# A change to a kernel

A Trainium2 kernel in Tile for eight cores. Each change is traced through the code before it is run; then its result is given, and at the end why.

## The inputs

From the reference program:

~~~python
kernel_name = 'mk_sandwich_d1_jaxref_r8_e312d3'
~~~

The reference program's inputs, by name, type and shape, before any split over the cores:

~~~text
L0_attn_x: bfloat16 [16, 256, 128]
L0_attn_W_qkv: bfloat16 [128, 384]
L0_attn_b_qkv: bfloat16 [384]
L0_attn_W_out: bfloat16 [128, 128]
L0_attn_b_out: bfloat16 [128]
L0_ffn_Wfc_s: bfloat16 [128, 512]
L0_ffn_bfc_s: bfloat16 [512]
L0_ffn_Wproj_s: bfloat16 [512, 128]
L0_ffn_bproj_s: bfloat16 [128]
L0_ffn_Wr: bfloat16 [128, 8]
L0_ffn_Wfc: bfloat16 [8, 128, 512]
L0_ffn_bfc: bfloat16 [8, 512]
L0_ffn_Wproj: bfloat16 [8, 512, 128]
L0_ffn_bproj: bfloat16 [8, 128]
~~~

## The kernel

This version passes the check below. Parts that the changes do not touch are left out, as marked.

~~~python
import math
import concourse.bass as bass
import concourse.tile as tile
from concourse import mybir
from concourse.kernels.custom_comms.operand import get_peer_info
from concourse.libnrt import PhysicalAddress, logical_to_physical_core_id
F32 = mybir.dt.float32
F16 = mybir.dt.float16
BF16 = mybir.dt.bfloat16
U32 = mybir.dt.uint32
ALU = mybir.AluOpType
ACT = mybir.ActivationFunctionType
P = 128
D = 128
NB = 2
NT = 4
H = 16
NE = 8
C = 4
HID = C * P
SCALE = 8 ** -0.5
CH = 64
EPS_HI = 134 * 2.0 ** -27
def input_shard_spec():
    return {"L0_attn_x": (("core_a", "core_b", "hbm"), None, None)}
def kernel(tc, ins, outs):
    nc = tc.nc
    out = outs[0]
    x = ins["L0_attn_x"]
    with (
        tc.sbuf_pool(name="const", bufs=1) as cp,
        tc.sbuf_pool(name="wts", bufs=1) as wp,
        tc.sbuf_pool(name="act", bufs=1) as ap,
        tc.sbuf_pool(name="work", bufs=3) as wk,
        tc.psum_pool(name="ph", bufs=2) as ph,
        tc.psum_pool(name="pa", bufs=2) as pa,
        tc.psum_pool(name="py", bufs=2) as py,
    ):
        nc.scalar.preload_act_table_set("natural_log_exp_and_others")
        x_sb = ap.tile([P, NB, 2, D], BF16, name="x_sb")
        xr = x[:, :, :].rearrange("b (p j) d -> b p j d", j=2)
        wqkv = wp.tile([P, 3 * D], BF16, name="wqkv")
        brow = wp.tile([P, 3 * D], BF16, name="brow")
        borow = wp.tile([P, D], BF16, name="borow")
        nc.sync.dma_start(out=x_sb[:, 0, :, :], in_=xr[0])
        nc.scalar.dma_start(out=wqkv[:], in_=ins["L0_attn_W_qkv"][:, :])
        nc.sync.dma_start(out=x_sb[:, 1, :, :], in_=xr[1])
        def zero(t, eng=None):
            (eng or nc.vector).memset(t.bitcast(F32), 0.0)
        onesr = cp.tile([P, P], F16, name="onesr")
# ... lines 51 to 53 left out
        epsd = cp.tile([P, H * 2], BF16, name="epsd")
# ... lines 55 to 57 left out
        ident = cp.tile([P, P], F16, name="ident")
        zero(ident[:])
        zero(brow[:])
        hblk = cp.tile([P, H], F32, name="hblk")
        nc.vector.memset(hblk[:], 1.0)
        mask01 = cp.tile([P, CH], F16, name="mask01")
        nc.vector.memset(mask01[:], 1.0)
        negm = cp.tile([P, 8, CH], BF16, name="negm")
        zero(negm[:])
        zero(borow[:])
        zrow = cp.tile([1, HID], BF16, name="zrow")
        zero(zrow[:])
        nc.scalar.dma_start(out=brow[0:1, :], in_=ins["L0_attn_b_qkv"][None, :])
        wout = wp.tile([P, D], BF16, name="wout")
        nc.sync.dma_start(out=wout[:], in_=ins["L0_attn_W_out"][:, :])
        nc.sync.dma_start(out=borow[0:1, :], in_=ins["L0_attn_b_out"][None, :])
        wrr = wp.tile([P, 2, NE], BF16, name="wrr")
        nc.sync.dma_start(out=wrr[:, 0, :], in_=ins["L0_ffn_Wr"][:, :])
        nc.sync.dma_start(out=wrr[:, 1, :], in_=ins["L0_ffn_Wr"][P - 1:P, :].broadcast_to([P, NE]))
        wraw = wp.tile([P, 9, HID], BF16, name="wraw")
        wlast = wp.tile([P, 9, HID], BF16, name="wlast")
        wfc = [wp.tile([P, HID], F16, name=f"wfc{e}") for e in range(9)]
        wpj = wp.tile([P, 9, C, D], BF16, name="wpj")
        bpj = wp.tile([P, D], BF16, name="bpj")
        zero(bpj[:])
        L = P - 1
# ... lines 84 to 100 left out
        epsc = cp.tile([P, 1], F32, name="epsc")
        nc.vector.memset(epsc[:], 1e-5)
        lnc = cp.tile([P, 1], F32, name="lnc")
# ... lines 104 to 116 left out
        hsel = cp.tile([P, 4], F32, name="hsel")
        identb = cp.tile([P, P], BF16, name="identb")
        vflat = [ap.tile([P, 2 * H * 2 * 9], F16, name=f"vblk{b}") for b in range(NB)]
# ... lines 120 to 124 left out
        iota8 = cp.tile([P, NE], F32, name="iota8")
        nc.gpsimd.iota(iota8[:], pattern=[[1, NE]], base=0, channel_multiplier=0,
                       allow_small_or_imprecise_dtypes=True)
        pm = cp.tile([P, 2, 2], F32, name="pm")
        nc.gpsimd.memset(pm[:, 0, :], 0.5)
        nc.gpsimd.memset(pm[:, 1, :], -0.5)
        neghalf = cp.tile([P, NT], F32, name="neghalf")
        nc.gpsimd.memset(neghalf[:], -0.5)
        gate = [ap.tile([P, 2, 9], F32, name=f"gate{b}") for b in range(NB)]
        gh = [ap.tile([P, 2, P], F16, name=f"gh{b}") for b in range(NB)]
# ... lines 135 to 137 left out
        def rsqrt_pool(dst, var):
            ve = wk.tile([P, 2], F32, name="ve")
            n = var.shape[1]
            nc.vector.tensor_scalar(out=ve[:, 0:n], in0=var, scalar1=1e-5, scalar2=None, op0=ALU.add)
            nc.gpsimd.tensor_tensor(out=dst, in0=ve[:, 0:n], in1=neghalf[:, 0:n], op=ALU.pow)
        def rsqrt_act(dst, var):
            n = var.shape[1]
            lnv = wk.tile([P, 2], F32, name="lnv")
            nc.scalar.activation(lnv[:, 0:n], var, ACT.Ln, bias=epsc[:])
            nc.scalar.activation(dst, lnv[:, 0:n], ACT.Exp, scale=-0.5)
        wqs = cp.tile([P, D], F16, name="wqs")
        bqs = cp.tile([P, D], F16, name="bqs")
        def scale_wq():
            nc.vector.tensor_scalar(out=wqs[:], in0=wqkv[:, 0:D], scalar1=SCALE, scalar2=None, op0=ALU.mult)
        def scale_bq():
            nc.vector.tensor_scalar(out=bqs[:], in0=brow[:, 0:D], scalar1=SCALE, scalar2=None, op0=ALU.mult)
        x1 = [[ap.tile([P, D], F32, name=f"x1_{b}{i}") for i in range(2)] for b in range(NB)]
        xf = [[ap.tile([P, D], F16, name=f"xf{b}{i}") for i in range(2)] for b in range(NB)]
        for b in range(NB):
            for i in range(2):
                nc.vector.memset(xf[b][i][:, D - 1:D], 1.0)
        xfT = [ap.tile([P, 2 * P], F16, name=f"xfT{b}") for b in range(NB)]
        acc = [[ap.tile([P, D], F32, name=f"acc{b}{i}") for i in range(2)] for b in range(NB)]
        out0 = ap.tile([P, 2, D], BF16, name="out0")
        out1 = ap.tile([P, 2, D], BF16, name="out1")
        wr = wp.tile([P, NE], F16, name="wr")
        S = [dict() for _ in range(NB)]
        def gather(cc, sem, dst, src):
            for arm in tc.SwitchCoreId([mybir.EngineType.Pool]):
                rank = arm.logical % 8
                first = arm.logical - rank
                at = [PhysicalAddress.from_phys(logical_to_physical_core_id(first + r, arm.node_id_4), node_id=arm.node_id_4)
                      for r in range(8)]
                if rank == 0:
                    cc.wait_entry_barrier(synchronizes=[dst[:]])
                    arrivals = sum(bin(get_peer_info(at[r], at[0]).peer_dma_mask).count("1") for r in range(1, 8))
                    cc.wait_inc(sem, arrivals, acquire=[dst[:]])
                else:
                    to = get_peer_info(at[rank], at[0])
                    cc.remote_dma(dst[:, rank, :], src, remote_sem=sem, pid=to.peer_pid, routing_id=to.peer_routing_id,
                                  dma_engine_mask=to.peer_dma_mask)
        hgs = {}
        ones2 = onesr[:].unsqueeze(1).broadcast_to([P, 2, P])
        def warm(n, pool, tag):
            w = pool.tile([P, 4, P], F32, name=tag)
            for _ in range(n):
                nc.tensor.matmul(w[:], lhsT=onesr[:], rhs=onesr[:].unsqueeze(1).broadcast_to([P, 4, P]), start=True, stop=True)
        def warm_s(b, n):
            for _ in range(n):
                nc.tensor.matmul(S[b]["ko"][:, 288:512], lhsT=onesr[:], rhs=ones2[:, :, 0:112], start=False, stop=True, skip_group_check=True)
        def warm_o(b, n):
            for _ in range(n):
                nc.tensor.matmul(S[b]["ko"][:, 0:256], lhsT=onesr[:], rhs=ones2, start=True, stop=True, skip_group_check=True)
        def ln1_bn(b, i):
            if i == 0:
                S[b]["mv"] = wk.tile([P, 2, 2], F32, name="mv")
                S[b]["rs"] = wk.tile([P, 2], F32, name="rs")
                S[b]["st1"] = [wk.tile([P, 6], F32, name="st", bufs=8) for _ in range(2)]
            nc.vector.bn_stats(out=S[b]["st1"][i][:], in_=x_sb[:, b, i, :])
        def ln1_fin(b):
            for i in range(2):
                nc.vector.bn_aggr(out=S[b]["mv"][:, i, :], in_=S[b]["st1"][i][:])
            rsqrt_act(S[b]["rs"][:], S[b]["mv"][:, :, 1])
        def ln1_apply(b):
            mv, rs = S[b]["mv"], S[b]["rs"]
            xn = wk.tile([P, 2, D], F16, name="xn", bufs=2)
            if b == 0:
                S[1]["tp2"] = S[0]["tp2"] = pa.tile([P, NB, 2, P], F16, name="a")
            tp = S[b]["tp2"][:, b, :, :]
            for i in range(2):
                nc.vector.tensor_scalar(out=xn[:, i, :], in0=x_sb[:, b, i, :], scalar1=mv[:, i, 0:1], scalar2=rs[:, i:i + 1],
                                        op0=ALU.subtract, op1=ALU.mult)
                nc.tensor.transpose(tp[:, i, :], xn[:, i, :], ident[:])
            S[b]["tp"] = tp
        def xnt(b, copy):
            xnT = wk.tile([P, 256], F16, name="xnT", bufs=2)
            copy(xnT[:].rearrange("k (p j) -> k j p", j=2), S[b]["tp"])
            S[b]["xnT"] = xnT
        def q_bias(b, q_ps, k_ps, one_bank):
            nc.tensor.matmul(k_ps, lhsT=brow[:, D:2 * D], rhs=ones2, start=True, stop=False, skip_group_check=True)
            nc.tensor.matmul(q_ps, lhsT=bqs[:], rhs=ones2, start=not one_bank, stop=False, skip_group_check=True)
            S[b]["qk"] = [q_ps, k_ps]
        def v_bias(b, v_ps):
            nc.tensor.matmul(v_ps[:], lhsT=onesr[:], rhs=brow[:, 2 * D:3 * D].unsqueeze(1).broadcast_to([P, 2, D]),
                             start=True, stop=False, skip_group_check=True)
            S[b]["v"] = v_ps
        def qk(b):
            xnT, qk_ps = S[b]["xnT"], S[b]["qk"]
            nc.tensor.matmul(qk_ps[0], lhsT=wqs[:], rhs=xnT[:], start=False, stop=True, skip_group_check=True)
            nc.tensor.matmul(qk_ps[1], lhsT=wqkv[:, D:2 * D], rhs=xnT[:], start=False, stop=True, skip_group_check=True)
        def expj(b, j):
            ee = wk.tile([P, 256], F16, name="eej", bufs=2)
            nc.scalar.activation(ee[:], S[b]["qk"][j], ACT.Exp)
            S[b].setdefault("ee", {})[j] = ee[:]
        def expf(b, both):
            ee = wk.tile([P, 2, 256], F16, name="ee", bufs=1)
            nc.scalar.activation(ee[:], both, ACT.Exp)
            S[b]["ee"] = [ee[:, j, :] for j in range(2)]
            S[b]["eef"] = ee[:]
        def vmm(b):
            xnT, v_ps = S[b]["xnT"], S[b]["v"]
            for i in range(2):
                nc.tensor.matmul(v_ps[:, i, :], lhsT=xnT[:, i * P:(i + 1) * P], rhs=wqkv[:, 2 * D:3 * D],
                                 start=False, stop=True, skip_group_check=True)
        def vev(b, c, copy):
            sl = slice(c * CH, (c + 1) * CH)
            copy(vblk[b][sl, :, :, c, 0:8], S[b]["v"][sl, :, :].rearrange("p i (h e) -> p i h e", h=H))
        def ee_min(ee):
            nc.vector.tensor_scalar(out=ee, in0=ee, scalar1=1.0, scalar2=1e-4, op0=ALU.min, op1=ALU.add)
        def feat(b, j):
            nm = "qk"[j] + "T"
            dst = ap.tile([P, 256], F16, name=f"{nm}{b}")
            S[b][nm] = dst
            nc.vector.scalar_tensor_tensor(out=dst[:], in0=S[b]["qk"][j], scalar=1.0001, in1=S[b]["ee"][j],
                                           op0=ALU.add, op1=ALU.max)
        def qx_new(b):
            S[b]["qx"] = ap.tile([P, 4, 256], F16, name=f"qx{b}")
        def qxa(b, j):
            nc.scalar.activation(S[b]["qx"][:, j, :], S[b]["qT"][:], ACT.Copy, scale=hsel[:, j:j + 1])
        def qxv(b, j, eng=None):
            (eng or nc.vector).tensor_scalar(out=S[b]["qx"][:, j, :], in0=S[b]["qT"][:], scalar1=hsel[:, j:j + 1], scalar2=None, op0=ALU.mult)
        def kt(b, pool, tag):
            ko = pool.tile([P, 512], F32, name=tag)
            S[b]["ko"] = ko
            S[b]["o"] = ko[:, 0:288].rearrange("p (h c e) -> p h c e", h=H, c=2)
            ktp = ko[:, 384:512].bitcast(F16).rearrange("p (i n) -> p i n", i=2)
            for i in range(2):
                nc.tensor.transpose(ktp[:, i, :], S[b]["kT"][:, i * P:(i + 1) * P], ident[:])
            S[b]["ktp"] = ktp
        def ktev(b):
            ktok = ap.tile([P, 2, P], F16, name=f"ktok{b}")
            nc.vector.tensor_copy(ktok[:], S[b]["ktp"])
            S[b]["ktok"] = ktok
        def sc_new(b):
            s0 = ph.tile([P, 2, 2, 4, CH], F32, name="h")
            s1 = ph.tile([P, 2, 2, 4, CH], F32, name="h")
            at = [s0[:, 0, :, :, :], s0[:, 1, :, :, :], s1[:, 0, :, :, :], s1[:, 1, :, :, :]]
            S[b]["s"] = {r: at[n] for n, r in enumerate(((0, 1, 2, 3), (1, 2, 3, 0))[b])}
            S[b]["PT"] = [wk.tile([P, 2, 4, CH], F16, name=f"PT{r}", bufs=2) for r in range(4)]
        def sc_mask(b, rs=(2, 3, 1)):
            for r in rs:
                nc.tensor.matmul(S[b]["s"][r], lhsT=identb[:], rhs=negm[:], start=True, stop=False, skip_group_check=True)
# ... lines 280 to 289 left out
        def relu_r(b, r):
            nc.scalar.activation(S[b]["PT"][r][:], S[b]["s"][r], ACT.Relu)
        def relu_i(b, r, i):
            nc.scalar.activation(S[b]["PT"][r][:, i, :, :], S[b]["s"][r][:, i, :, :], ACT.Relu)
        def maskv(b):
            nc.vector.tensor_tensor(out=S[b]["PT"][0][:], in0=S[b]["s"][0],
                                    in1=mask01[:].unsqueeze(1).unsqueeze(1).broadcast_to([P, 2, 4, CH]), op=ALU.mult)
        def states(b):
            ktok = S[b]["ktok"]
            st_ps = py.tile([P, 3, H, 9], F32, name="y")
            plan = [(0, 0, 0), (1, 0, 0), (2, 0, 0), (2, 1, 0), (1, 0, 1), (2, 0, 1)]
            for n, (g, i, c) in enumerate(plan):
                sl = slice(0, CH) if c == 0 else slice(0, P)
                nc.tensor.matmul(st_ps[:, g, :, :], lhsT=ktok[sl, i, :], rhs=vblk[b][sl, i, :, c, :],
                                 start=(n == 0), stop=(n == len(plan) - 1), skip_group_check=True)
            S[b]["st"] = st_ps
        def stm(b):
            t = wk.tile([P, 3, H, 9], F16, name="stm")
            nc.vector.tensor_tensor(out=t[:], in0=S[b]["st"][:],
                                    in1=hblk[:].unsqueeze(1).unsqueeze(3).broadcast_to([P, 3, H, 9]), op=ALU.mult)
            S[b]["stm"] = t
        def ao(b, groups):
            PT, o_ps = S[b]["PT"], S[b]["o"]
            for r in groups:
                for h in range(4):
                    for i in range(2):
                        nc.tensor.matmul(o_ps[i * CH:(i + 1) * CH, 4 * r + h, :, :], lhsT=PT[r][:, i, h, :],
                                         rhs=vblk[b][:, i, 4 * r + h, :, :], start=False, stop=False, skip_group_check=True)
        def ao_eps(b):
            nc.tensor.matmul(S[b]["o"][:, :, :, 8], lhsT=onesr[:], rhs=epsd[:].rearrange("p (h c) -> p h c", c=2), start=True,
                             stop=False, skip_group_check=True)
        def ao_states(b):
            qT, st, o_ps = S[b]["qT"], S[b]["stm"], S[b]["o"]
            for i in range(2):
                for c in range(2):
                    g = 2 * i + c
                    if g == 0:
                        continue
                    nc.tensor.matmul(o_ps[i * CH:(i + 1) * CH, :, c, :], lhsT=qT[:, g * CH:(g + 1) * CH], rhs=st[:, g - 1, :, :],
                                     start=False, stop=(c == 1), skip_group_check=True)
        def nrm1(b):
            S[b]["rec"] = wk.tile([P, H, 2], F32, name="rec")
            nc.vector.reciprocal(out=S[b]["rec"][:], in_=S[b]["o"][:, :, :, 8])
        def nrm2(b):
            o_sb = wk.tile([P, 2, H, 8], F16, name="o_sb")
            nc.vector.tensor_tensor(out=o_sb[:].rearrange("p c h e -> p h c e"), in0=S[b]["o"][:, :, :, 0:8],
                                    in1=S[b]["rec"][:].unsqueeze(3).broadcast_to([P, H, 2, 8]), op=ALU.mult)
            S[b]["osb"] = o_sb
        def tpo(b):
            o_sb = S[b]["osb"]
            tp = S[b]["ktp"]
            for c in range(2):
                nc.tensor.transpose(tp[:, c, :], o_sb[:, c, :, :].rearrange("p h e -> p (h e)"), ident[:])
            S[b]["tpo"] = tp
        def yp_bias(b):
            y_ps = pa.tile([P, 2, D], F32, name="a")
            nc.tensor.matmul(y_ps[:], lhsT=onesr[:], rhs=borow[:].unsqueeze(1).broadcast_to([P, 2, D]), start=True, stop=False,
                             skip_group_check=True)
            S[b]["yp"] = y_ps
        def ot(b, copy):
            oT = wk.tile([P, 2, 2, CH], F16, name="oT")
            copy(oT[:].rearrange("p i c q -> p c i q"), S[b]["tpo"].rearrange("p c (i q) -> p c i q", i=2))
            S[b]["oT"] = oT
        def wo(b):
            oT, y_ps = S[b]["oT"], S[b]["yp"]
            oTj = oT[:].rearrange("p i c q -> p (i c q)").rearrange("p (n j) -> p j n", j=2)
            for i in range(2):
                nc.tensor.matmul(y_ps[:, i, :], lhsT=oTj[:, i, :], rhs=wout[:], start=False, stop=True, skip_group_check=True)
        def pair(b, m, r):
            mv = wk.tile([P, 2, 2], F32, name="mvp", bufs=4)
            rs = wk.tile([P, 2], F32, name="rsp", bufs=4)
            S[b][m] = [mv[:, i, :] for i in range(2)]
            S[b][m + "t"] = mv
            S[b][r] = [rs[:, i:i + 1] for i in range(2)]
            S[b][r + "t"] = rs
            return mv, rs
        lnp = {}
        def ln_bn(b, m, i, src):
            if i == 0:
                lnp[b, m] = [wk.tile([P, 6], F32, name="st", bufs=8) for _ in range(2)]
            nc.vector.bn_stats(out=lnp[b, m][i][:], in_=src)
        def ln_fin(b, m, r, rsqrt):
            mv, rs = pair(b, m, r)
            for i in range(2):
                nc.vector.bn_aggr(out=mv[:, i, :], in_=lnp[b, m][i][:])
            rsqrt(rs[:], mv[:, :, 1])
        def ln_joint(b, src, m, r, rsqrt=rsqrt_pool):
            for i in range(2):
                ln_bn(b, m, i, src(i))
            ln_fin(b, m, r, rsqrt)
        def vx_eps(b):
            S[b]["vxe"] = ap.tile([P, 2], F32, name=f"vxe{b}")
            nc.vector.tensor_scalar(out=S[b]["vxe"][:], in0=S[b]["mv"][:, :, 1], scalar1=1e-5, scalar2=None, op0=ALU.add)
        def cov(b, i):
            if i == 0:
                S[b]["cov"] = wk.tile([P, 2], F32, name="cov")
            junk = wk.tile([P, D], F32, name="prod", bufs=2)
            nc.vector.scalar_tensor_tensor(out=junk[:], in0=x_sb[:, b, i, :], scalar=S[b]["mv"][:, i, 0:1],
                                           in1=S[b]["yp"][:, i, :], op0=ALU.subtract, op1=ALU.mult,
                                           accum_out=S[b]["cov"][:, i:i + 1])
        def rsqrt_act2(dst, var):
            lnv = wk.tile([P, 2], F32, name="lnv")
            nc.scalar.activation(lnv[:], var, ACT.Ln, bias=epsc[:])
            nc.scalar.activation(dst, lnv[:], ACT.Exp, scale=-0.5)
            S[0]["rs2"] = wk.tile([P, 2], F32, name="rs2", bufs=1)
            nc.scalar.activation(S[0]["rs2"][:], lnv[:], ACT.Exp, scale=-0.5, bias=lnc[:])
        def vy_half(b):
            S[b]["vy"] = wk.tile([P, 2], F32, name="vy")
            nc.vector.tensor_scalar(out=S[b]["vy"][:], in0=S[b]["mvbt"][:, :, 1], scalar1=D / 2.0, scalar2=None, op0=ALU.mult)
        def tt(eng, name, in0, in1, op):
            t = wk.tile([P, 2], F32, name=name)
            eng.tensor_tensor(out=t[:], in0=in0, in1=in1, op=op)
            return t[:]
        def x1_w2(b):
            S[b]["w"] = wk.tile([P, 2], F32, name="xw")
            for i in range(2):
                nc.vector.scalar_tensor_tensor(out=S[b]["w"][:, i:i + 1], in0=S[b]["vy"][:, i:i + 1], scalar=S[b]["rb"][i],
                                               in1=S[b]["cov"][:, i:i + 1], op0=ALU.mult, op1=ALU.add)
        def cov2(b):
            S[b]["c2"] = wk.tile([P, 2], F32, name="c2")
            nc.vector.tensor_scalar(out=S[b]["c2"][:], in0=S[b]["cov"][:], scalar1=2.0 / D, scalar2=None, op0=ALU.mult)
        def x1_rs_act(b):
            S[b]["rc"], lnv = [], [wk.tile([P, 1], F32, name="lnv1") for _ in range(2)]
            for i in range(2):
                nc.scalar.activation(lnv[i][:], S[b]["w"][:, i:i + 1], ACT.Ln, bias=S[b]["vxe"][:, i:i + 1],
                                     scale=S[b]["rs2"][:, i:i + 1])
            for i in range(2):
                rc = wk.tile([P, 1], F32, name="rc1", bufs=4)
                nc.scalar.activation(rc[:], lnv[i][:], ACT.Exp, scale=-0.5)
                S[b]["rc"].append(rc[:])
        def x1_rs_pool(b):
            g, rs = nc.gpsimd, S[b]["rbt"][:]
            w = tt(g, "pw", tt(g, "pt", S[b]["mvbt"][:, :, 1], rs, ALU.mult), S[b]["c2"][:], ALU.add)
            ve = tt(g, "pv", tt(g, "pu", w, rs, ALU.mult), S[b]["vxe"][:], ALU.add)
            rc = wk.tile([P, 2], F32, name="rc2", bufs=1)
            g.tensor_tensor(out=rc[:], in0=ve, in1=neghalf[:, 0:2], op=ALU.pow)
            S[b]["rc"] = [rc[:, i:i + 1] for i in range(2)]
        def x1_cm(b):
            S[b]["cm"] = wk.tile([P, 2], F32, name="cm", bufs=2)
            nc.vector.tensor_tensor(out=S[b]["cm"][:], in0=S[b]["mvbt"][:, :, 0], in1=S[b]["rbt"][:], op=ALU.mult)
        def x1_mc(b):
            mc = tt(nc.vector, "mc", S[b]["cm"][:], S[b]["mv"][:, :, 0], ALU.add)
            S[b]["mc"] = [mc[:, i:i + 1] for i in range(2)]
        def x1_add(b, i):
            nc.vector.scalar_tensor_tensor(out=x1[b][i][:], in0=S[b]["yp"][:, i, :], scalar=S[b]["rb"][i],
                                           in1=x_sb[:, b, i, :], op0=ALU.mult, op1=ALU.add)
        def xf_apply(b, i):
            nc.vector.tensor_scalar(out=xf[b][i][:, 0:D - 1], in0=x1[b][i][:, 0:D - 1], scalar1=S[b]["mc"][i],
                                    scalar2=S[b]["rc"][i], op0=ALU.subtract, op1=ALU.mult)
        def xf_tr(b, i):
            if i == 0:
                S[b]["tpx"] = pa.tile([P, 2 * P], F16, name="a")
            nc.tensor.transpose(S[b]["tpx"][:, i * P:(i + 1) * P], xf[b][i][:], ident[:])
        def xf_ev(b, copy):
            copy(xfT[b][:], S[b]["tpx"][:])
        def xf_ev1(b, i, copy):
            copy(xfT[b][:, i * P:(i + 1) * P], S[b]["tpx"][i])
        def x1_fix(b):
            for i in range(2):
                nc.gpsimd.tensor_scalar(out=x1[b][i][:], in0=x1[b][i][:], scalar1=S[b]["cm"][:, i:i + 1], scalar2=0.0,
                                        op0=ALU.subtract, op1=ALU.add)
        def logits(b):
            lg = pa.tile([P, 2, NE], F32, name="a")
            for i in range(2):
                nc.tensor.matmul(lg[:, i, :], lhsT=xfT[b][:, i * P:(i + 1) * P], rhs=wr[:], start=True, stop=True)
            S[b]["lg"] = lg
        def route_max(b):
            S[b]["mx"] = wk.tile([P, 2, NE], F32, name="mx")
            for i in range(2):
                nc.vector.max(out=S[b]["mx"][:, i, :], in_=S[b]["lg"][:, i, :])
        def route_ix(b):
            S[b]["ix"] = wk.tile([P, 2, NE], U32, name="ix")
            for i in range(2):
                nc.vector.max_index(out=S[b]["ix"][:, i, :], in_max=S[b]["mx"][:, i, :], in_values=S[b]["lg"][:, i, :])
        def route_dd(b):
            S[b]["dd"] = wk.tile([P, 2], F32, name="dd")
            mx = S[b]["mx"]
            nc.vector.tensor_tensor(out=S[b]["dd"][:], in0=mx[:, :, 0], in1=mx[:, :, 1], op=ALU.subtract)
        def route_ixf(b):
            S[b]["ixf"] = wk.tile([P, 2, 2], F32, name="ixf")
            nc.vector.tensor_copy(S[b]["ixf"][:], S[b]["ix"][:, :, 0:2])
        def route1(b):
            route_max(b)
            route_ix(b)
            route_dd(b)
            route_ixf(b)
        def tanh(b):
            th = wk.tile([P, 2], F32, name="th")
            nc.scalar.activation(th[:], S[b]["dd"][:], ACT.Tanh, scale=0.5)
            S[b]["th"] = th
        def route2(b):
            ixf, th = S[b]["ixf"], S[b]["th"]
            oh = wk.tile([P, 2, 2, NE], F32, name="oh")
            nc.vector.tensor_tensor(out=oh[:], in0=iota8[:].unsqueeze(1).unsqueeze(1).broadcast_to([P, 2, 2, NE]),
                                    in1=ixf[:].rearrange("p i k -> p k i").unsqueeze(3).broadcast_to([P, 2, 2, NE]),
                                    op=ALU.is_equal)
            ab = wk.tile([P, 2, 2], F32, name="ab")
            nc.gpsimd.tensor_tensor(out=ab[:], in0=S[b]["th"][:].unsqueeze(1).broadcast_to([P, 2, 2]), in1=pm[:], op=ALU.mult)
            nc.gpsimd.tensor_scalar(out=ab[:], in0=ab[:], scalar1=0.5, scalar2=None, op0=ALU.add)
            nc.gpsimd.tensor_tensor(out=oh[:], in0=oh[:], in1=ab[:].unsqueeze(3).broadcast_to([P, 2, 2, NE]), op=ALU.mult)
            nc.gpsimd.tensor_tensor(out=gate[b][:, :, 1:9], in0=oh[:, 0, :, :], in1=oh[:, 1, :, :], op=ALU.add)
        gTs = {}
        def gate_h(b):
            nc.gpsimd.tensor_copy(gh[b][:, :, 0:9], gate[b][:])
        def gate_tr(b):
            S[b]["gtp"] = pa.tile([P, 2, P], F16, name="a")
            for i in range(2):
                nc.tensor.transpose(S[b]["gtp"][:, i, :], gh[b][:, i, :], ident[:])
        def gate_ev(b, copy):
            gTs[b] = wk.tile([P, 2, P], F16, name="gT", bufs=2)
            copy(gTs[b][:], S[b]["gtp"][:])
        def fc(u, parts=1):
            e, b = u
            h_ps = ph.tile([P, C, 256], F32, name="h")
            n = 256 // parts
            for t in range(0, 256, n):
                for c in range(C):
                    wsl = wfc[e][:].rearrange("p (q c) -> p c q", c=C)[:, c, :]
                    nc.tensor.matmul(h_ps[:, c, t:t + n], lhsT=wsl, rhs=xfT[b][:, t:t + n], start=True, stop=True)
            hgs[u] = h_ps
        def act(u):
            hg = wk.tile([P, C, 256], F16, name="hg", bufs=6)
            nc.scalar.activation(hg[:], hgs[u][:], ACT.Gelu_apprx_tanh)
            hgs[u] = hg
        yps = {}
        def proj(u, tiles=(0, 1), pool=None):
            e, b = u
            hg = hgs[u]
            y_ps = pa.tile([P, 2, D], F32, name="a") if pool is pa else py.tile([P, 2, D], F32, name="y")
            for n, i in enumerate(tiles):
                if e == 0:
                    nc.tensor.matmul(y_ps[:, n, :], lhsT=gTs[b][:, i, :], rhs=bpj[:], start=(n == 0), stop=False,
                                     skip_group_check=True)
                for c in range(C):
                    nc.tensor.matmul(y_ps[:, n, :], lhsT=hg[:, c, i * P:(i + 1) * P], rhs=wpj[:, e, c, :],
                                     start=(e != 0 and c == 0 and n == 0), stop=(c == C - 1), skip_group_check=True)
                yps[u, i] = y_ps[:, n, :]
        def accum(u, i):
            e, b = u
            y, g, a = yps[u, i], gate[b][:, i, e:e + 1], acc[b][i][:]
            if e == 0:
                nc.vector.tensor_tensor(out=a, in0=y, in1=a, op=ALU.add)
            elif e == 1:
                nc.vector.tensor_scalar(out=a, in0=y, scalar1=g, scalar2=None, op0=ALU.mult)
            else:
                nc.vector.scalar_tensor_tensor(out=a, in0=y, scalar=g, in1=a, op0=ALU.mult, op1=ALU.add)
        def f_center(b, i):
            nc.vector.tensor_scalar(out=acc[b][i][:], in0=acc[b][i][:], scalar1=S[b]["mvd"][i][:, 0:1], scalar2=None,
                                    op0=ALU.subtract)
        def f_out(b, i, dst):
            nc.vector.scalar_tensor_tensor(out=dst, in0=acc[b][i][:], scalar=S[b]["rd"][i], in1=x1[b][i][:], op0=ALU.mult,
                                           op1=ALU.add)
        fst = {}
        def f_bn(b, i):
            fst[i] = wk.tile([P, 6], F32, name="st", bufs=8)
            nc.vector.bn_stats(out=fst[i][:], in_=acc[b][i][:])
        def f_fin(b):
            mv = [wk.tile([P, 2], F32, name="mvc", bufs=4) for _ in range(2)]
            rd = [wk.tile([P, 1], F32, name="rc", bufs=4) for _ in range(2)]
            lnv = [wk.tile([P, 1], F32, name="lnv1") for _ in range(2)]
            S[b]["mvd"], S[b]["rd"] = [m[:] for m in mv], [r[:] for r in rd]
            for i in range(2):
                nc.vector.bn_aggr(out=mv[i][:], in_=fst[i][:])
            for i in range(2):
                nc.scalar.activation(lnv[i][:], mv[i][:, 1:2], ACT.Ln, bias=epsc[:])
            for i in range(2):
                nc.scalar.activation(rd[i][:], lnv[i][:], ACT.Exp, scale=-0.5)
        def back_tables():
            nc.scalar.preload_act_table_set("natural_log_exp_and_others")
        def switch_tables(rc):
            junk = wk.tile([P, 1], F32, name="junk")
            nc.scalar.activation(junk[:], rc, ACT.Gelu_apprx_tanh)
        every0 = ap.tile([P, 8, 2 * D], BF16, name="every0")
        every1 = ap.tile([P, 8, 2 * D], BF16, name="every1")
        outr = out[:, :, :].rearrange("(r b) (p j) d -> b p r (j d)", b=NB, j=2)
        nc.gpsimd.memset(every1[:].rearrange("p r f -> p (r f)").bitcast(F32), 0.0)
        units = [(e, b) for b in range(NB) for e in (1, 2, 3, 4, 5, 6, 7, 8, 0)]
        def wprep(e):
            nc.gpsimd.tensor_tensor(out=wfc[e][:], in0=wraw[:, e, :], in1=wlast[:, e, :], op=ALU.subtract)
        ET = mybir.EngineType
        with tc.manual_schedule(engines={ET.PE, ET.DVE, ET.Activation, ET.Pool}):
            V, A = nc.vector.tensor_copy, nc.scalar.copy
# ... lines 572 to 577 left out
            scale_bq()
            nc.vector.tensor_copy(identb[:], ident[:])
            sc_new(0)
            q_bias(0, *[S[0]["s"][r][:, 0, :, :].rearrange("p j q -> p (j q)") for r in (2, 0)], False)
            ln1_apply(0)
            v0 = py.tile([P, 2, D], F32, name="y")
            v1 = pa.tile([P, 2, D], F32, name="a")
# ... lines 585 to 598 left out
            qk1 = py.tile([P, 2, 256], F32, name="y")
# ... lines 600 to 670 left out
            relu_i(1, 3, 1)
            switch_tables(S[0]["rc"][1])
            states(1)
            ao_eps(1)
# ... lines 675 to 679 left out
            S[0]["tpx"] = [pa.tile([P, P], F16, name="a") for _ in range(2)]
            tpx = S[0]["tpx"]
            nc.tensor.transpose(tpx[0][:], xf[0][0][:], ident[:])
            xf_apply(0, 1)
            nc.tensor.transpose(tpx[1][:], xf[0][1][:], ident[:])
            xf_ev1(0, 0, V)
            xf_ev1(0, 1, V)
            for e in (6, 7):
                wprep(e)
            maskv(1)
            stm(1)
            fc(units[0], 2)
            act(units[0])
            logits(0)
            ao(1, (3,))
            yp_bias(1)
            fc(units[1])
            ao(1, (0,))
            ao_states(1)
            route_max(0)
            route_ix(0)
            route_dd(0)
            route_ixf(0)
            tanh(0)
            act(units[1])
            route2(0)
            nrm1(1)
            nrm2(1)
            wprep(8)
            wprep(0)
            U = units
            mid = {
                1: lambda: wo(1),
                5: lambda: gate_tr(0),
                6: lambda: (xf_ev(1, A), gate_ev(0, A)),
                7: lambda: logits(1),
                8: lambda: tanh(1),
                12: lambda: (gate_tr(1), gate_ev(1, A)),
            }
            def accs(n, between=()):
                accum(U[n], 0)
                for f in between:
                    f()
                accum(U[n], 1)
            yp1 = lambda i: S[1]["yp"][:, i, :]
            dve = {
                0: lambda: (tpo(1), gate_h(0), ot(1, V), accs(0)),
                1: lambda: (ln_bn(1, "mvb", 0, yp1(0)), ln_bn(1, "mvb", 1, yp1(1)),
                            ln_fin(1, "mvb", "rb", rsqrt_pool), accs(1), cov(1, 0), cov(1, 1), cov2(1), x1_rs_pool(1)),
                2: lambda: (accs(2), x1_cm(1), x1_add(1, 0), x1_mc(1), x1_add(1, 1)),
                3: lambda: (accs(3), xf_apply(1, 0), xf_apply(1, 1), x1_fix(0), x1_fix(1)),
                7: lambda: (route1(1), accs(7)),
                8: lambda: (route2(1), accs(8)),
            }
            PIECES = 9
            todo = [(n, i) for n in range(PIECES, 18) for i in range(2)]
            between = {
                9: lambda: gate_h(1),
                10: lambda: (ln_bn(0, "mvd", 0, acc[0][0][:]), ln_bn(0, "mvd", 1, acc[0][1][:]), ln_fin(0, "mvd", "rd", rsqrt_pool)),
                11: lambda: (f_center(0, 0), f_center(0, 1)),
                12: lambda: (f_out(0, 0, out0[:, 0, :]), f_out(0, 1, out0[:, 1, :])),
            }
            def pieces(n, k):
                now, todo[:] = todo[:k], todo[k:]
                for m, i in now:
                    proj(U[m], (i,), pa if i else None)
                for j, (m, i) in enumerate(now):
                    accum(U[m], i)
                    if j == 0 and n in between:
                        between[n]()
            def slot(n):
                if n == 6:
                    xf_tr(1, 0)
                    xf_tr(1, 1)
                if n + 2 < 18:
                    fc(U[n + 2])
                if n in mid:
                    mid[n]()
                if n + 2 < 18:
                    act(U[n + 2])
                if n == 15:
                    back_tables()
                if n < PIECES:
                    proj(U[n])
                    dve[n]() if n in dve else accs(n)
                else:
                    pieces(n, 1 if n in (11, 13) else 2)
            for n in range(13):
                slot(n)
            with tc.collective(replica_groups=[list(range(8))], shared_outs=[every0[:], every1[:]], sems=2) as cc:
                cc.remote_dma_broadcast_einops(every0[:], out0[:].rearrange("p t d -> p (t d)"), remote_sem=cc.sems[0],
                                               repeat="R p f -> S p R f")
                cc.wait_inc(cc.sems[0], 16, acquire=[every0[:]])
                nc.sync.dma_start(out=outr[0], in_=every0[:])
                for n in range(13, 16):
                    slot(n)
                while todo:
                    pieces(16, 2)
                f_bn(1, 0)
                f_bn(1, 1)
                f_fin(1)
                f_center(1, 0)
                f_center(1, 1)
                f_out(1, 0, out1[:, 0, :])
                f_out(1, 1, out1[:, 1, :])
                gather(cc, cc.sems[1], every1, out1[:].rearrange("p t d -> p (t d)"))
                nc.sync.dma_start(out=outr[1][:, 1:8, :], in_=every1[:, 1:8, :])
                nc.scalar.dma_start(out=outr[1][:, 0, :], in_=out1[:].rearrange("p t d -> p (t d)"))
~~~

## The check

Each version is built for the chip and then run in the instruction-level simulator with its race detector on. The run must end, and the outputs must be finite and agree with the reference within bounds. A version can fail by a data race, a semaphore race, a deadlock, NaN or inf, wrong values, a read of memory that it has not written, or a refusal by the build. The simulator fills memory that was never written with NaN and refuses most reads of bytes that still belong to an earlier tile. Tile gives a tile its slot at its first write; tiles of one tag take their slots in the order in which the code first writes them, while other ready work may be reordered; a deadlock over slots is found when the kernel is built.

## Change 1, to the kernel above

~~~diff
--- before.py
+++ after.py
@@ -2,6 +2,7 @@
 import concourse.bass as bass
 import concourse.tile as tile
 from concourse import mybir
+from concourse.ap import dram_disjoint_views
 from concourse.kernels.custom_comms.operand import get_peer_info
 from concourse.libnrt import PhysicalAddress, logical_to_physical_core_id
 F32 = mybir.dt.float32
@@ -44,7 +45,7 @@
         borow = wp.tile([P, D], BF16, name="borow")
         nc.sync.dma_start(out=x_sb[:, 0, :, :], in_=xr[0])
         nc.scalar.dma_start(out=wqkv[:], in_=ins["L0_attn_W_qkv"][:, :])
-        nc.sync.dma_start(out=x_sb[:, 1, :, :], in_=xr[1])
+        nc.sync.dma_start(out=x_sb[:, 1, :, :], in_=x[1].rearrange("(i p) d -> p i d", i=2))
         def zero(t, eng=None):
             (eng or nc.vector).memset(t.bitcast(F32), 0.0)
         onesr = cp.tile([P, P], F16, name="onesr")
@@ -158,23 +159,25 @@
                 nc.vector.memset(xf[b][i][:, D - 1:D], 1.0)
         xfT = [ap.tile([P, 2 * P], F16, name=f"xfT{b}") for b in range(NB)]
         acc = [[ap.tile([P, D], F32, name=f"acc{b}{i}") for i in range(2)] for b in range(NB)]
+        accB = ap.tile([P, D], F32, name="accB")
+        accBh = ap.tile([P, D], F16, name="accBh")
         out0 = ap.tile([P, 2, D], BF16, name="out0")
-        out1 = ap.tile([P, 2, D], BF16, name="out1")
+        out1 = [ap.tile([P, D], BF16, name=f"out1{i}") for i in range(2)]
         wr = wp.tile([P, NE], F16, name="wr")
         S = [dict() for _ in range(NB)]
-        def gather(cc, sem, dst, src):
+        def gather(cc, sem, buf, dst, src):
             for arm in tc.SwitchCoreId([mybir.EngineType.Pool]):
                 rank = arm.logical % 8
                 first = arm.logical - rank
                 at = [PhysicalAddress.from_phys(logical_to_physical_core_id(first + r, arm.node_id_4), node_id=arm.node_id_4)
                       for r in range(8)]
                 if rank == 0:
-                    cc.wait_entry_barrier(synchronizes=[dst[:]])
+                    cc.wait_entry_barrier(synchronizes=[buf])
                     arrivals = sum(bin(get_peer_info(at[r], at[0]).peer_dma_mask).count("1") for r in range(1, 8))
-                    cc.wait_inc(sem, arrivals, acquire=[dst[:]])
+                    cc.wait_inc(sem, arrivals, acquire=[buf])
                 else:
                     to = get_peer_info(at[rank], at[0])
-                    cc.remote_dma(dst[:, rank, :], src, remote_sem=sem, pid=to.peer_pid, routing_id=to.peer_routing_id,
+                    cc.remote_dma(dst(rank), src, remote_sem=sem, pid=to.peer_pid, routing_id=to.peer_routing_id,
                                   dma_engine_mask=to.peer_dma_mask)
         hgs = {}
         ones2 = onesr[:].unsqueeze(1).broadcast_to([P, 2, P])
@@ -211,7 +214,7 @@
             S[b]["tp"] = tp
         def xnt(b, copy):
             xnT = wk.tile([P, 256], F16, name="xnT", bufs=2)
-            copy(xnT[:].rearrange("k (p j) -> k j p", j=2), S[b]["tp"])
+            copy(xnT[:].rearrange("k (p j) -> k j p", j=2) if b == 0 else xnT[:].rearrange("k (j p) -> k j p", j=2), S[b]["tp"])
             S[b]["xnT"] = xnT
         def q_bias(b, q_ps, k_ps, one_bank):
             nc.tensor.matmul(k_ps, lhsT=brow[:, D:2 * D], rhs=ones2, start=True, stop=False, skip_group_check=True)
@@ -352,7 +355,7 @@
             S[b]["oT"] = oT
         def wo(b):
             oT, y_ps = S[b]["oT"], S[b]["yp"]
-            oTj = oT[:].rearrange("p i c q -> p (i c q)").rearrange("p (n j) -> p j n", j=2)
+            oTj = oT[:].rearrange("p i c q -> p (i c q)").rearrange("p (n j) -> p j n" if b == 0 else "p (j n) -> p j n", j=2)
             for i in range(2):
                 nc.tensor.matmul(y_ps[:, i, :], lhsT=oTj[:, i, :], rhs=wout[:], start=False, stop=True, skip_group_check=True)
         def pair(b, m, r):
@@ -498,41 +501,56 @@
         def gate_ev(b, copy):
             gTs[b] = wk.tile([P, 2, P], F16, name="gT", bufs=2)
             copy(gTs[b][:], S[b]["gtp"][:])
-        def fc(u, parts=1):
-            e, b = u
+        def fc(n, parts=1):
+            b, ((e0, i0), (e1, i1)) = units[n]
             h_ps = ph.tile([P, C, 256], F32, name="h")
-            n = 256 // parts
-            for t in range(0, 256, n):
+            if e0 == e1:
+                w = 256 // parts
+                todo = [(e0, t, t, w) for t in range(0, 256, w)]
+            else:
+                todo = [(e0, 0, i0 * P, P), (e1, P, i1 * P, P)]
+            for e, at, t, w in todo:
                 for c in range(C):
                     wsl = wfc[e][:].rearrange("p (q c) -> p c q", c=C)[:, c, :]
-                    nc.tensor.matmul(h_ps[:, c, t:t + n], lhsT=wsl, rhs=xfT[b][:, t:t + n], start=True, stop=True)
-            hgs[u] = h_ps
-        def act(u):
-            hg = wk.tile([P, C, 256], F16, name="hg", bufs=6)
-            nc.scalar.activation(hg[:], hgs[u][:], ACT.Gelu_apprx_tanh)
-            hgs[u] = hg
+                    nc.tensor.matmul(h_ps[:, c, at:at + w], lhsT=wsl, rhs=xfT[b][:, t:t + w], start=True, stop=True)
+            hgs[n] = h_ps
+        def act(n):
+            hg = wk.tile([P, C, 256], F16, name="hg", bufs=7)
+            nc.scalar.activation(hg[:], hgs[n][:], ACT.Gelu_apprx_tanh)
+            hgs[n] = hg
         yps = {}
-        def proj(u, tiles=(0, 1), pool=None):
-            e, b = u
-            hg = hgs[u]
+        def proj(n, halves=(0, 1), pool=None):
+            b, parts = units[n]
+            hg = hgs[n]
             y_ps = pa.tile([P, 2, D], F32, name="a") if pool is pa else py.tile([P, 2, D], F32, name="y")
-            for n, i in enumerate(tiles):
+            for k, s in enumerate(halves):
+                e, i = parts[s]
+                y = y_ps[:, k, :]
                 if e == 0:
-                    nc.tensor.matmul(y_ps[:, n, :], lhsT=gTs[b][:, i, :], rhs=bpj[:], start=(n == 0), stop=False,
-                                     skip_group_check=True)
+                    nc.tensor.matmul(y, lhsT=gTs[b][:, i, :], rhs=bpj[:], start=(k == 0), stop=False, skip_group_check=True)
+                last = e == 0 and b == 1 and i == 1
                 for c in range(C):
-                    nc.tensor.matmul(y_ps[:, n, :], lhsT=hg[:, c, i * P:(i + 1) * P], rhs=wpj[:, e, c, :],
-                                     start=(e != 0 and c == 0 and n == 0), stop=(c == C - 1), skip_group_check=True)
-                yps[u, i] = y_ps[:, n, :]
-        def accum(u, i):
-            e, b = u
-            y, g, a = yps[u, i], gate[b][:, i, e:e + 1], acc[b][i][:]
+                    nc.tensor.matmul(y, lhsT=hg[:, c, s * P:(s + 1) * P], rhs=wpj[:, e, c, :],
+                                     start=(e != 0 and c == 0 and k == 0), stop=(c == C - 1 and not last), skip_group_check=True)
+                if last:
+                    nc.tensor.matmul(y, lhsT=ident[:], rhs=accBh[:], start=False, stop=True, skip_group_check=True)
+                yps[n, s] = y
+        def accum(n, s):
+            b, parts = units[n]
+            e, i = parts[s]
+            y, g, a = yps[n, s], gate[b][:, i, e:e + 1], acc[b][i][:]
+            dst, first = a, e == 1
+            if b == 1 and i == 1 and e:
+                first = e <= 2
+                if e % 2:
+                    a = accB[:]
+                    dst = accBh[:] if e == 7 else a
             if e == 0:
-                nc.vector.tensor_tensor(out=a, in0=y, in1=a, op=ALU.add)
-            elif e == 1:
-                nc.vector.tensor_scalar(out=a, in0=y, scalar1=g, scalar2=None, op0=ALU.mult)
+                nc.vector.tensor_tensor(out=dst, in0=y, in1=a, op=ALU.add)
+            elif first:
+                nc.vector.tensor_scalar(out=dst, in0=y, scalar1=g, scalar2=None, op0=ALU.mult)
             else:
-                nc.vector.scalar_tensor_tensor(out=a, in0=y, scalar=g, in1=a, op0=ALU.mult, op1=ALU.add)
+                nc.vector.scalar_tensor_tensor(out=dst, in0=y, scalar=g, in1=a, op0=ALU.mult, op1=ALU.add)
         def f_center(b, i):
             nc.vector.tensor_scalar(out=acc[b][i][:], in0=acc[b][i][:], scalar1=S[b]["mvd"][i][:, 0:1], scalar2=None,
                                     op0=ALU.subtract)
@@ -540,30 +558,32 @@
             nc.vector.scalar_tensor_tensor(out=dst, in0=acc[b][i][:], scalar=S[b]["rd"][i], in1=x1[b][i][:], op0=ALU.mult,
                                            op1=ALU.add)
         fst = {}
-        def f_bn(b, i):
-            fst[i] = wk.tile([P, 6], F32, name="st", bufs=8)
-            nc.vector.bn_stats(out=fst[i][:], in_=acc[b][i][:])
-        def f_fin(b):
-            mv = [wk.tile([P, 2], F32, name="mvc", bufs=4) for _ in range(2)]
-            rd = [wk.tile([P, 1], F32, name="rc", bufs=4) for _ in range(2)]
-            lnv = [wk.tile([P, 1], F32, name="lnv1") for _ in range(2)]
-            S[b]["mvd"], S[b]["rd"] = [m[:] for m in mv], [r[:] for r in rd]
-            for i in range(2):
-                nc.vector.bn_aggr(out=mv[i][:], in_=fst[i][:])
-            for i in range(2):
-                nc.scalar.activation(lnv[i][:], mv[i][:, 1:2], ACT.Ln, bias=epsc[:])
-            for i in range(2):
-                nc.scalar.activation(rd[i][:], lnv[i][:], ACT.Exp, scale=-0.5)
+        def f_stats(b, i):
+            st = wk.tile([P, 6], F32, name="st", bufs=8)
+            mv = wk.tile([P, 2], F32, name="mvc", bufs=4)
+            nc.vector.bn_stats(out=st[:], in_=acc[b][i][:])
+            nc.vector.bn_aggr(out=mv[:], in_=st[:])
+            S[b].setdefault("mvd", {})[i] = mv[:]
+        def f_rs(b, i, rsqrt):
+            rd = wk.tile([P, 1], F32, name="rc", bufs=4)
+            rsqrt(rd[:], S[b]["mvd"][i][:, 1:2])
+            S[b].setdefault("rd", {})[i] = rd[:]
         def back_tables():
             nc.scalar.preload_act_table_set("natural_log_exp_and_others")
         def switch_tables(rc):
             junk = wk.tile([P, 1], F32, name="junk")
             nc.scalar.activation(junk[:], rc, ACT.Gelu_apprx_tanh)
         every0 = ap.tile([P, 8, 2 * D], BF16, name="every0")
-        every1 = ap.tile([P, 8, 2 * D], BF16, name="every1")
-        outr = out[:, :, :].rearrange("(r b) (p j) d -> b p r (j d)", b=NB, j=2)
+        every1 = ap.tile([P, 8, D], BF16, name="every1")
+        every2 = nc.dram_tensor("every2", [8, P, D], BF16)
         nc.gpsimd.memset(every1[:].rearrange("p r f -> p (r f)").bitcast(F32), 0.0)
-        units = [(e, b) for b in range(NB) for e in (1, 2, 3, 4, 5, 6, 7, 8, 0)]
+        views = dram_disjoint_views(out[:, :, :], 3)
+        outb0 = views[0].rearrange("(r b) (p j) d -> b p r (j d)", b=NB, j=2)[0]
+        outb1 = [views[1 + i].rearrange("(r b) (i p) d -> b i p r d", b=NB, i=2)[1][i] for i in range(2)]
+        outb1w = views[2].rearrange("(r b) (i q s) d -> b i q r (s d)", b=NB, i=2, q=16)[1][1]
+        units = [(0, ((e, 0), (e, 1))) for e in (1, 2, 3, 4, 5, 6, 7, 8, 0)]
+        units += [(1, ((e, 0), (e + 1, 0))) for e in (1, 3, 5, 7)] + [(1, ((0, 0), (0, 1)))]
+        units += [(1, ((e, 1), (e + 1, 1))) for e in (1, 3, 5, 7)]
         def wprep(e):
             nc.gpsimd.tensor_tensor(out=wfc[e][:], in0=wraw[:, e, :], in1=wlast[:, e, :], op=ALU.subtract)
         ET = mybir.EngineType
@@ -688,12 +708,12 @@
                 wprep(e)
             maskv(1)
             stm(1)
-            fc(units[0], 2)
-            act(units[0])
+            fc(0, 2)
+            act(0)
             logits(0)
             ao(1, (3,))
             yp_bias(1)
-            fc(units[1])
+            fc(1)
             ao(1, (0,))
             ao_states(1)
             route_max(0)
@@ -701,26 +721,25 @@
             route_dd(0)
             route_ixf(0)
             tanh(0)
-            act(units[1])
+            act(1)
             route2(0)
             nrm1(1)
             nrm2(1)
             wprep(8)
             wprep(0)
-            U = units
             mid = {
                 1: lambda: wo(1),
                 5: lambda: gate_tr(0),
                 6: lambda: (xf_ev(1, A), gate_ev(0, A)),
                 7: lambda: logits(1),
                 8: lambda: tanh(1),
-                12: lambda: (gate_tr(1), gate_ev(1, A)),
+                11: lambda: (gate_tr(1), gate_ev(1, A)),
             }
             def accs(n, between=()):
-                accum(U[n], 0)
+                accum(n, 0)
                 for f in between:
                     f()
-                accum(U[n], 1)
+                accum(n, 1)
             yp1 = lambda i: S[1]["yp"][:, i, :]
             dve = {
                 0: lambda: (tpo(1), gate_h(0), ot(1, V), accs(0)),
@@ -732,19 +751,23 @@
                 8: lambda: (route2(1), accs(8)),
             }
             PIECES = 9
-            todo = [(n, i) for n in range(PIECES, 18) for i in range(2)]
+            todo = [(n, s) for n in range(PIECES, 18) for s in range(2) if (n, s) != (13, 1)] + [(13, 1)]
             between = {
-                9: lambda: gate_h(1),
-                10: lambda: (ln_bn(0, "mvd", 0, acc[0][0][:]), ln_bn(0, "mvd", 1, acc[0][1][:]), ln_fin(0, "mvd", "rd", rsqrt_pool)),
-                11: lambda: (f_center(0, 0), f_center(0, 1)),
-                12: lambda: (f_out(0, 0, out0[:, 0, :]), f_out(0, 1, out0[:, 1, :])),
+                9: lambda: (gate_h(1), ln_bn(0, "mvd", 0, acc[0][0][:]), ln_bn(0, "mvd", 1, acc[0][1][:]),
+                            ln_fin(0, "mvd", "rd", rsqrt_pool)),
+                10: lambda: (f_center(0, 0), f_center(0, 1)),
+                11: lambda: (f_out(0, 0, out0[:, 0, :]), f_out(0, 1, out0[:, 1, :])),
+                14: lambda: (f_stats(1, 0), f_rs(1, 0, rsqrt_pool)),
+                15: lambda: (f_center(1, 0), f_out(1, 0, out1[0][:])),
             }
+            banks = [py, pa]
             def pieces(n, k):
                 now, todo[:] = todo[:k], todo[k:]
-                for m, i in now:
-                    proj(U[m], (i,), pa if i else None)
-                for j, (m, i) in enumerate(now):
-                    accum(U[m], i)
+                for m, s in now:
+                    proj(m, (s,), banks[0])
+                    banks.reverse()
+                for j, (m, s) in enumerate(now):
+                    accum(m, s)
                     if j == 0 and n in between:
                         between[n]()
             def slot(n):
@@ -752,36 +775,36 @@
                     xf_tr(1, 0)
                     xf_tr(1, 1)
                 if n + 2 < 18:
-                    fc(U[n + 2])
+                    fc(n + 2)
                 if n in mid:
                     mid[n]()
                 if n + 2 < 18:
-                    act(U[n + 2])
+                    act(n + 2)
                 if n == 15:
                     back_tables()
                 if n < PIECES:
-                    proj(U[n])
+                    proj(n)
                     dve[n]() if n in dve else accs(n)
                 else:
-                    pieces(n, 1 if n in (11, 13) else 2)
-            for n in range(13):
+                    pieces(n, 1 if n in (11, 14) else 2)
+            for n in range(12):
                 slot(n)
-            with tc.collective(replica_groups=[list(range(8))], shared_outs=[every0[:], every1[:]], sems=2) as cc:
+            with tc.collective(replica_groups=[list(range(8))], shared_outs=[every0[:], every1[:], every2.ap()], sems=3) as cc:
                 cc.remote_dma_broadcast_einops(every0[:], out0[:].rearrange("p t d -> p (t d)"), remote_sem=cc.sems[0],
                                                repeat="R p f -> S p R f")
                 cc.wait_inc(cc.sems[0], 16, acquire=[every0[:]])
-                nc.sync.dma_start(out=outr[0], in_=every0[:])
-                for n in range(13, 16):
+                nc.sync.dma_start(out=outb0, in_=every0[:])
+                for n in range(12, 16):
                     slot(n)
+                gather(cc, cc.sems[1], every1[:], lambda r: every1[:, r, :], out1[0][:])
+                nc.sync.dma_start(out=outb1[0][:, 1:8, :], in_=every1[:, 1:8, :])
+                nc.scalar.dma_start(out=outb1[0][:, 0, :], in_=out1[0][:])
                 while todo:
                     pieces(16, 2)
-                f_bn(1, 0)
-                f_bn(1, 1)
-                f_fin(1)
-                f_center(1, 0)
+                f_stats(1, 1)
+                f_rs(1, 1, rsqrt_act)
                 f_center(1, 1)
-                f_out(1, 0, out1[:, 0, :])
-                f_out(1, 1, out1[:, 1, :])
-                gather(cc, cc.sems[1], every1, out1[:].rearrange("p t d -> p (t d)"))
-                nc.sync.dma_start(out=outr[1][:, 1:8, :], in_=every1[:, 1:8, :])
-                nc.scalar.dma_start(out=outr[1][:, 0, :], in_=out1[:].rearrange("p t d -> p (t d)"))
+                f_out(1, 1, out1[1][:])
+                gather(cc, cc.sems[2], every2.ap(), lambda r: every2.ap()[r], out1[1][:])
+                nc.sync.dma_start(out=outb1w[:, 1:8, :], in_=every2.ap().rearrange("r (q s) d -> q r (s d)", q=16)[:, 1:8, :])
+                nc.scalar.dma_start(out=outb1[1][:, 0, :], in_=out1[1][:])
~~~

### Trace

1. Hunks in order.
- An import of `dram_disjoint_views`.
- Batch 1 of `x_sb` is loaded as `(i p)` instead of `(p j)`.
- New SBUF tiles `accB` (512 B) and `accBh` (256 B); `out1` becomes two [P,128] tiles.
- `gather` takes a buffer and a destination function.
- `xnt` and `wo` change token order for b=1.
- `fc`, `act`, `proj` and `accum` take a unit index; `hg` goes from 6 to 7 slots.
- `f_stats`/`f_rs` replace `f_bn`/`f_fin`.
- `every1` halves; `every2` is a DRAM tensor [8,128,128]; three views of `out`; a new unit list.
- `mid` 12 moves to 11; `todo`, `between` and `pieces` change.
- The collective opens after slot 11, with three semaphores and two gathers.

2. Token order of batch 1. `x[1].rearrange("(i p) d -> p i d", i=2)` puts token 128i+p at (p,i). The copy to `xnT` uses `"k (j p) -> k j p"`, so column 128j+p holds that token: natural order, as attention needs. In `wo`, `"p (j n) -> p j n"` gives rows n of tile i as token 128i+n. `x1_add` then pairs `yp[:, i]` with `x_sb[:, 1, i]`, the same token. Batch 0 keeps 2p+j throughout.

3. `fc` by hand. `fc(0, 2)`: e0==e1, w=128, two trips. `fc(9)`: parts (1,0),(2,0), so columns 0..127 hold expert 1 and 128..255 expert 2, both from `xfT[1][:, 0:128]`. `fc(13)` is expert 0 on both tiles. `fc(17)` reads `xfT[1][:, 128:256]` for experts 7 and 8. Each matmul has `start=True, stop=True`, so a cleared bit elsewhere in the bank loses no sum. `proj` reads `hg[:, c, s * P:(s + 1) * P]`, indexed by half rather than token tile, which matches.

4. Order of pieces. Slots 9 and 10 take two each; 11 takes (11,0); 12 takes (11,1),(12,0); 13 takes (12,1),(13,0); 14 takes (14,0); 15 takes (14,1),(15,0). Six remain, in three calls: (15,1),(16,0); (16,1),(17,0); (17,1),(13,1). The list of 18 is exhausted.

5. Is `acc[1][0]` complete when `f_stats(1, 0)` reads it? Its last term is (13,0), expert 0, in slot 13; `between[14]` follows. The Pool rsqrt in slot 14 precedes `f_center(1, 0)` in slot 15, and `f_out` fills `out1[0]` before the first gather. For batch 0, unit 8 ends in slot 8, statistics come in slot 9, centering in 10 and `out0` in 11, before the collective.

6. Sums of tile (1,1). e=1 writes `accB` by `tensor_scalar`; e=2 writes `acc[1][1]`; 3 and 5 add to `accB`; e=7 writes `accBh` from `accB`; 4, 6 and 8 add to `acc`. (17,0) is e=7, in the second remaining call; the `accBh` matmul belongs to (13,1) in the third. So its writer comes first. Both matmul operands, `ident` and `accBh`, are F16 in SBUF. The bias matmul opens the bank with `start=True`, the four projections add with `stop=False`, and the identity matmul adds `accBh`. That is one group per bank, in line with the Trainium skill's rule that the first matmul clears the written-bits and the rest accumulate. Expert 0 then adds `acc`, all nine terms.

7. Gate transpose. `gate_h(1)` is in slot 9, `gate_tr(1)` and `gate_ev(1, A)` in slot 11, and the first user is (13,0) in slot 13. In order.

8. Slots over `hg`. Could long-lived unit 13 stop `act(17)`? At slot 15, units 13 to 17 are live: five of seven. Even in rotation, tile 17 follows tile 10, finished in slot 10. No cycle.

9. PSUM. `ph` has 4 banks, `pa` 2 and `py` 2: 8 in all. `banks.reverse()` alternates py/pa; slot 11 writes `gtp` into pa and its piece into py. Each piece is read by the same call's `accum`, so two slots suffice. SBUF: +2048 for `hg`, +768 for the accumulators, −2048 for `every1`; `out1` is unchanged at 512 B. Net 768 B, small.

10. Single-column rsqrt. `rsqrt_pool` and `rsqrt_act` slice by n=1. `rsqrt_act` runs after `back_tables()` in slot 15, itself after `act(17)`, so no Gelu needs the table afterwards. `S[1]["mvd"]` is a dict, and `S[0]["mvd"]` a list from `pair`; they never mix.

11. The gathers. Each has its own semaphore (1 and 2), so neither count can be met by the other. On rank 0, Pool blocks in the first `wait_inc`; later tail work uses `rsqrt_act`, not Pool, and the other ranks send without waiting on rank 0's tail. `acquire=[buf]` orders the following `sync` DMA.

12. Output regions. `outb0` is even rows; `outb1[0]` and `outb1w` are token halves of odd rows. `outb1w` is [16,8,1024], with the `every2` source sliced to [16,7,1024]. Row 0 is written separately from `out1[i]`. The three views do not overlap.

13. Who writes `every2` on ranks 1 to 7? Nobody: `cc.remote_dma(dst(rank), ...)` lands on rank 0 only, yet every rank runs the DMA from `every2.ap()` rows 1..7. `every1` has its `memset` to 0.0; `every2` has none. On those ranks unwritten DRAM is copied into `out`. On rank 0 all seven rows arrive before the read. Already before this change, ranks 1 to 7 wrote zeros in these rows of `out`, so a passing check cannot compare their values there. Whether a plain DRAM copy of unwritten bytes is refused, or those outputs are tested for finiteness, cannot be settled from the printed lines.

14. Weighing. Arithmetic, ordering, slots and semaphores close. The riskiest access is the read of `every2` on ranks other than 0; on rank 0 `cc.wait_inc(sem, arrivals, acquire=[buf])` closes it. A pass is expected, with an unwritten DRAM read, or the NaN it carries, as the main alternative.

Verdict before the run: it passes the check (chance of passing: 62 in 100).

### Result

The version produced NaN or inf.

~~~text
concourse.bass_interp.WorkerFailure: Worker process crashed during simulation: 2 (exit code 1), 3 (exit code 1), 4 (exit code 1), 5 (exit code 1), 6 (exit code 1), 7 (exit code 1), 8 (exit code 1)
Worker 2 raised bass_rust.NonfiniteError: every2 has 114688 nan elements, 100%
(The other workers' errors are in this exception's `raised`, and on stderr.)
~~~

## Trying a fix

Step 13 found this fault. The 114688 NaN elements are 7·128·128, rows 1 to 7 of `every2`, wholly unwritten in workers 2 to 8. A repair must write them before the collective; the zeroed `every1` supplies finite rows on every rank, through its own `memset`.

~~~diff
--- before.py
+++ after.py
@@ -578,4 +578,5 @@
         every2 = nc.dram_tensor("every2", [8, P, D], BF16)
         nc.gpsimd.memset(every1[:].rearrange("p r f -> p (r f)").bitcast(F32), 0.0)
+        nc.sync.dma_start(out=every2.ap().rearrange("r p d -> p r d"), in_=every1[:])
         views = dram_disjoint_views(out[:, :, :], 3)
         outb0 = views[0].rearrange("(r b) (p j) d -> b p r (j d)", b=NB, j=2)[0]
~~~

Both sides of the new DMA are [128, 8, 128] BF16, so it gives `every2` defined zeros on all ranks without more SBUF. Rank 0 must finish it before peers write; `shared_outs` and `synchronizes=[buf]` name both buffers. The main risks are an unordered zero write or read against the remote writes, and a fault in the second gather that the NaN hid. Chance of passing: 80 in 100.

The patched version passed the check.

The run confirms that the zero copy and both gathers pass together; the patched version was not run on a chip. The patch cures the unwritten read and keeps the change whole, at the price of one more DMA, whose row 0 no later line reads. The first cause says "must write them before the collective", which is too strict: on ranks 1 to 7, before their own read is enough. No other printed landing buffer lacks a writer.

## Why change 1 failed

The rule that decides the case rests on the check and the printed message: memory that was never written holds NaN, and NaN in a bfloat16 value that a plain DMA reads fails the version, whether or not that value is compared with the reference. Before the change both token halves landed in `every1`, and `nc.gpsimd.memset(every1[:]..., 0.0)` gave the ranks that only send something finite to read.

On a chip those rows would carry whatever the DRAM held, where the version before the change carries zeros.

The trace in hindsight. Step 13 reached the exact access: "every rank runs the DMA from `every2.ap()` rows 1..7. `every1` has its `memset` to 0.0; `every2` has none." It then said that the matter "cannot be settled from the printed lines", although the check's own text settles it. Its argument that values there are not compared says nothing about finiteness, since the earlier kernel's zeros were finite.

Step 14 rightly called the read of `every2` on ranks other than 0 the riskiest access, but the closing line that it gave, `cc.wait_inc(sem, arrivals, acquire=[buf])`, stands in rank 0's arm. The other ranks' arm contains no such wait and they receive nothing, so the expected pass did not follow.

Step 11 is also wrong in saying that "Pool blocks in the first `wait_inc`". By default that call executes nothing; the later reads and writes of the acquired buffer wait for the count. This did not affect the failure.

To carry over. When a gather's landing buffer is replaced by a new tensor, list for each rank who writes its bytes before that rank's own read, and check that bytes which only the old buffer's `memset` covered have a writer or are no longer read; a rank that only sends still runs the read after the join.
